# A change to a kernel

A Trainium2 kernel in raw Bass. Each change is traced through the code before it is run; then its result is given, and at the end why.

## The reference

~~~python
import numpy as np
import jax
import jax.numpy as jnp
def _softmax(x, axis=-1):
    return jax.nn.softmax(x, axis=axis)
def _gelu(x):
    return jax.nn.gelu(x, approximate=True)
def _silu(x):
    return jax.nn.silu(x)
def _sigmoid(x):
    return jax.nn.sigmoid(x)
def _layernorm(x, axis=-1, eps=1e-05):
    m = jnp.mean(x, axis=axis, keepdims=True)
    v = jnp.var(x, axis=axis, keepdims=True)
    return (x - m) / jnp.sqrt(v + eps)
def _scatter_add(tgt, idx, src, axis=0):
    return tgt.at[idx].add(src)
def _segment_sum(src, seg, n):
    return jax.ops.segment_sum(src, seg, n)
kernel_name = 'mk_adaln_d1_jaxref_r8_b6ec93'
def setup_inputs(seed: int=0):
    np.random.seed(seed)
    _w = jnp.asarray
    def _L0_attn_setup():
        import jax, jax.numpy as jnp
        import numpy as np
        EMB = 128
        NQ = 16
        NKV = 4
        D = 64
        B, S = (1, 256)
        ROPE_BASE = 10000.0
        def _rotary(t):
            d = t.shape[-1]
            inv_freq = 1.0 / ROPE_BASE ** (jnp.arange(0, d, 2, dtype=jnp.float32) / d)
            pos = jnp.arange(t.shape[1], dtype=jnp.float32)
            ang = pos[:, None] * inv_freq[None, :]
            cos = jnp.concatenate([jnp.cos(ang), jnp.cos(ang)], axis=-1)[None, :, None, :]
            sin = jnp.concatenate([jnp.sin(ang), jnp.sin(ang)], axis=-1)[None, :, None, :]
            x1, x2 = (t[..., :d // 2], t[..., d // 2:])
            t_rot = jnp.concatenate([-x2, x1], axis=-1)
            return t * cos + t_rot * sin
        key = jax.random.key(seed)
        ks = jax.random.split(key, 5)
        std = 0.02
        return {'x': jax.random.normal(ks[0], (B, S, EMB), jnp.float32), 'Wq': jax.random.normal(ks[1], (EMB, NQ * D), jnp.float32) * std, 'bq': jnp.zeros((NQ * D,), jnp.float32), 'Wk': jax.random.normal(ks[2], (EMB, NKV * D), jnp.float32) * std, 'bk': jnp.zeros((NKV * D,), jnp.float32), 'Wv': jax.random.normal(ks[3], (EMB, NKV * D), jnp.float32) * std, 'bv': jnp.zeros((NKV * D,), jnp.float32), 'Wo': jax.random.normal(ks[4], (NQ * D, EMB), jnp.float32) * std, 'bo': jnp.zeros((EMB,), jnp.float32)}
    _L0_attn_in = _L0_attn_setup()
    def _L0_ffn_setup():
        import jax, jax.numpy as jnp
        import numpy as np
        W_SCALE = 0.02
        TOP_K = 2
        key = jax.random.key(seed)
        ks = jax.random.split(key, 5)
        B, S, H, I, E = (2, 128, 128, 512, 8)
        return {'x': jax.random.normal(ks[0], (B, S, H), dtype=jnp.float32), 'gate': jax.random.normal(ks[1], (H, E), dtype=jnp.float32) * W_SCALE, 'experts_w1': jax.random.normal(ks[2], (E, H, I), dtype=jnp.float32) * W_SCALE, 'experts_w2': jax.random.normal(ks[3], (E, I, H), dtype=jnp.float32) * W_SCALE, 'experts_w3': jax.random.normal(ks[4], (E, H, I), dtype=jnp.float32) * W_SCALE}
    _L0_ffn_in = _L0_ffn_setup()
    _L0_c = _w((lambda *s: np.random.randn(*s).astype(np.float32) * 0.05)(1, 128))
    _L0_wmod = _w((lambda *s: np.random.randn(*s).astype(np.float32) * 0.05)(128, 6 * 128) * 128 ** (-0.5))
    _d = {'L0_attn_x': _L0_attn_in['x'], 'L0_attn_Wq': _L0_attn_in['Wq'], 'L0_attn_bq': _L0_attn_in['bq'], 'L0_attn_Wk': _L0_attn_in['Wk'], 'L0_attn_bk': _L0_attn_in['bk'], 'L0_attn_Wv': _L0_attn_in['Wv'], 'L0_attn_bv': _L0_attn_in['bv'], 'L0_attn_Wo': _L0_attn_in['Wo'], 'L0_attn_bo': _L0_attn_in['bo'], 'L0_ffn_gate': _L0_ffn_in['gate'], 'L0_ffn_experts_w1': _L0_ffn_in['experts_w1'], 'L0_ffn_experts_w2': _L0_ffn_in['experts_w2'], 'L0_ffn_experts_w3': _L0_ffn_in['experts_w3'], 'L0_c': _L0_c, 'L0_wmod': _L0_wmod}
    _x0 = _d['L0_attn_x']
    _d['L0_attn_x'] = jax.random.normal(jax.random.fold_in(jax.random.key(seed), 1), (1, 2048, 128), dtype=_x0.dtype)
    del _x0
    return _d
def reference(L0_attn_x, L0_attn_Wq, L0_attn_bq, L0_attn_Wk, L0_attn_bk, L0_attn_Wv, L0_attn_bv, L0_attn_Wo, L0_attn_bo, L0_ffn_gate, L0_ffn_experts_w1, L0_ffn_experts_w2, L0_ffn_experts_w3, L0_c, L0_wmod):
    def _L0_attn_ref(x, Wq, bq, Wk, bk, Wv, bv, Wo, bo):
        import jax, jax.numpy as jnp
        import numpy as np
        EMB = 128
        NQ = 16
        NKV = 4
        D = 64
        B, S = (1, 256)
        ROPE_BASE = 10000.0
        def _rotary(t):
            d = t.shape[-1]
            inv_freq = 1.0 / ROPE_BASE ** (jnp.arange(0, d, 2, dtype=jnp.float32) / d)
            pos = jnp.arange(t.shape[1], dtype=jnp.float32)
            ang = pos[:, None] * inv_freq[None, :]
            cos = jnp.concatenate([jnp.cos(ang), jnp.cos(ang)], axis=-1)[None, :, None, :]
            sin = jnp.concatenate([jnp.sin(ang), jnp.sin(ang)], axis=-1)[None, :, None, :]
            x1, x2 = (t[..., :d // 2], t[..., d // 2:])
            t_rot = jnp.concatenate([-x2, x1], axis=-1)
            return t * cos + t_rot * sin
        b, s, _ = x.shape
        g = NQ // NKV
        q = (x @ Wq + bq).reshape(b, s, NQ, D)
        k = (x @ Wk + bk).reshape(b, s, NKV, D)
        v = (x @ Wv + bv).reshape(b, s, NKV, D)
        q = _rotary(q)
        k = _rotary(k)
        qg = q.reshape(b, s, NKV, g, D)
        scale = 1.0 / jnp.sqrt(jnp.float32(D))
        logits = jnp.einsum('bqhgd,bkhd->bhgqk', qg, k) * scale
        causal = jnp.tril(jnp.ones((s, s), bool))
        logits = jnp.where(causal, logits, jnp.float32(-1e+30))
        w = jax.nn.softmax(logits, axis=-1)
        out = jnp.einsum('bhgqk,bkhd->bqhgd', w, v).reshape(b, s, NQ * D)
        return out @ Wo + bo
    def _L0_ffn_ref(x, gate, experts_w1, experts_w2, experts_w3):
        import jax, jax.numpy as jnp
        import numpy as np
        W_SCALE = 0.02
        TOP_K = 2
        E = experts_w1.shape[0]
        router_logits = jnp.einsum('bsh,he->bse', x, gate)
        routing_weights, selected = jax.lax.top_k(router_logits, TOP_K)
        routing_weights = jax.nn.softmax(routing_weights, axis=-1)
        onehot = jax.nn.one_hot(selected, E, dtype=x.dtype)
        tok_w = jnp.einsum('bsk,bske->bse', routing_weights, onehot)
        g = jnp.einsum('bsh,ehi->ebsi', x, experts_w1)
        u = jnp.einsum('bsh,ehi->ebsi', x, experts_w3)
        hid = jax.nn.silu(g) * u
        eo = jnp.einsum('ebsi,eih->ebsh', hid, experts_w2)
        out = jnp.einsum('ebsh,bse->bsh', eo, tok_w)
        return out
    x = L0_attn_x
    mod = (_silu(L0_c) @ L0_wmod).reshape(L0_c.shape[0], 6, 1, -1)
    sa, ca, ga, sb, cb, gb = (mod[:, 0], mod[:, 1], mod[:, 2], mod[:, 3], mod[:, 4], mod[:, 5])
    ga = (2 * (ga >= 0) - 1) * jnp.maximum(jnp.abs(ga), 0.25)
    gb = (2 * (gb >= 0) - 1) * jnp.maximum(jnp.abs(gb), 0.25)
    h = _layernorm(x, axis=-1) * (1 + ca) + sa
    x = x + ga * _L0_attn_ref(h, L0_attn_Wq, L0_attn_bq, L0_attn_Wk, L0_attn_bk, L0_attn_Wv, L0_attn_bv, L0_attn_Wo, L0_attn_bo)
    h = _layernorm(x, axis=-1) * (1 + cb) + sb
    x = x + gb * _L0_ffn_ref(h, L0_ffn_gate, L0_ffn_experts_w1, L0_ffn_experts_w2, L0_ffn_experts_w3)
    return x
_drawn_inputs = setup_inputs
def setup_inputs(seed=0):
    import zlib
    import numpy as np
    out = dict(_drawn_inputs(seed))
    spreads = {'L0_attn_bq': (0.0, 0.8),
     'L0_attn_bk': (0.0, 0.8),
     'L0_attn_bv': (0.0, 0.536),
     'L0_attn_bo': (0.0, 0.323)}
    factors = {'L0_attn_Wq': 8.0,
     'L0_attn_Wk': 8.0,
     'L0_attn_Wv': 8.0,
     'L0_attn_Wo': 3.813,
     'L0_ffn_gate': 8.0,
     'L0_ffn_experts_w1': 8.0,
     'L0_ffn_experts_w2': 8.0,
     'L0_ffn_experts_w3': 8.0}
    for name, (base, spread) in spreads.items():
        noise = np.random.default_rng([zlib.crc32(name.encode()), seed]).standard_normal(out[name].shape)
        drawn = base * np.exp(spread * noise) if base else spread * noise
        out[name] = jnp.asarray(drawn.astype(out[name].dtype))
    for name, factor in factors.items():
        out[name] = (out[name] * factor).astype(out[name].dtype)
    return out
~~~

## The kernel

This version passes the check below. Parts that the changes do not touch are left out, as marked.

~~~python
from contextlib import ExitStack
import numpy as np
import concourse.bass as bass
from concourse import mybir
ALU = mybir.AluOpType
ACT = mybir.ActivationFunctionType
AX = mybir.AxisListType
F32 = mybir.dt.float32
F32R = mybir.dt.float32r
BF16 = mybir.dt.bfloat16
P = 128
BANK = 512
HEAD = 64
HALF = HEAD // 2
# ... lines 15 to 17 left out
ROPE_BASE = 10000.0
def rotary_tables(tokens):
    inv_freq = (1.0 / np.float32(ROPE_BASE) ** (np.arange(0, HEAD, 2, dtype=np.float32) / np.float32(HEAD)))
# ... lines 21 to 32 stand in the diff
    }
def block_kernel(nc, x_in, Wq, bq, Wk, bk, Wv, bv, Wo, bo, gate, w1, w2, w3, c, wmod,
                 cos, sin, ident_in, causal_in, out):
    T, E = x_in.shape[1], x_in.shape[2]
    GROUPS = Wk.shape[1] // HEAD
    QH = Wq.shape[1] // HEAD // GROUPS
    PAIRS = QH // 2
    TILES = T // P
    QK = (QH + 1) * HEAD
    QKV = QK + HEAD
    NX, INNER = w1.shape[0], w1.shape[2]
    IT = INNER // P
    SLOT_TILES = 2 * TILES + NX
    SLOT_QUADS, Y_ROWS = 4, 8
    ROW = E + 4
    W_FIRST, W_STEP, FIRST, TOKEN = range(E, ROW)
    Y_SPACE = 3 * T + SLOT_TILES * P
# ... lines 50 to 55 stand in the diff
    assert E == P and SCALE == 0.125 and QH == 4
    PAIR_STEPS = range(CHUNKS * PAIRS)
    N_J = CHUNKS * PAIRS
# ... lines 59 to 107 left out
    before = np.cumsum([0.0] + [weight(x) for x in main])
# ... lines 109 to 112 left out
        before[k] = before[k - 1]
    def place(items, lo, hi):
        at = [begin[int(x)] + (x % 1) * (begin[int(x) + 1] - begin[int(x)]) for x in (lo, hi)]
# ... lines 116 to 141 left out
    last_pair = [
        place(diag_steps(5), 6.05, 6.1), place(tail_steps(5), 6.15, 6.5),
        place([("ln_stats", 0)], 6.54, 6.55), place([("ln_scale", 0)], 6.59, 6.6),
        place([("ln_turn", r) for r in range(CHUNKS - 1)], 6.66, 6.72),
        place([("router", 0)], 6.76, 6.78), place([("count", 0)], 6.9, 6.92),
        place([("send", t) for t in range(EARLY)], 6.95, 7.9), place([("weights", e) for e in range(EARLY_LOWS)], 7.2, 7.6),
        place(diag_steps(7), 8.01, 8.38), place(tail_steps(7)[:-1], 8.4, 9.0),
    ]
    def group_order(*more):
        return [y for items in ([(float(b), x) for b, x in zip(before, main) if x[0] != "gap"], [(begin[end], x) for x in pending],
# ... lines 152 to 158 stand in the diff
    for k in range(2 * TB + 2):
        i = TILES + k
# ... lines 161 to 166 stand in the diff
            maxima_first = maxima_first[n:]
    steps = of_group(lead_in, -1)
    placed = []
    for g in range(GROUPS):
        order = group_order(*(next_group if g < GROUPS - 1 else last_pair))
        at = [(p + g * begin[end], x) for (p, _), x in zip(order, of_group([x for _, x in order], g))]
# ... lines 173 to 211 left out
    with ExitStack() as ctx:
        def sb(name, shape, dt=F32):
            return ctx.enter_context(nc.sbuf_tensor(name, shape, dt))
        def sem(name):
            return ctx.enter_context(nc.semaphore(name))
        PS = ctx.enter_context(nc.psum_tensor("PS", [P, 8, BANK], F32))
        SCORES, RING, AV = 0, 2, 6
        ident = sb("ident", [P, P])
# ... lines 220 to 228 left out
        hT = in_lower(TILES, P)
        wqkv, bqkv = in_lower(GROUPS, QKV), in_lower(GROUPS, QKV)
        cos_sb, sin_sb = in_lower(TILES, HALF), in_lower(TILES, HEAD)
# ... lines 232 to 236 left out
        c_sb = sb("c_sb", [P, 1])
        ones = sb("ones", [P, HEAD])
        gate_sb = sb("gate_sb", [P, NX])
        modcol = sb("modcol", [P, 4])
        gates = sb("gates", [P, 2, E])
        XA = sb("XA", [P, TILES, E])
        stats = sb("stats", [P, TILES, 6])
        moments = sb("moments", [P, TILES, 2])
        rstd = sb("rstd", [P, TILES])
# ... lines 246 to 249 left out
        at = 0
# ... lines 251 to 268 left out
        inv_cols = sb("inv_cols", [P, BANK // 32])
# ... lines 270 to 273 left out
        X = full[:, 0].rearrange("p a b -> p (a b)").rearrange("p (i e) -> p i e", e=E)
        flat = full[:, :].rearrange("p q a b -> p (q a b)")
        normed = flat[:, 3 * TB * BANK:4 * TB * BANK].rearrange("p (i e) -> p i e", e=E)
        wmod_sb = full[:, 1].rearrange("p a b -> p (a b)")[:, 0:6 * E]
        causal = full[:, 2, 0, 0:2 * P].rearrange("p (a b) -> p a b", b=P)
# ... lines 279 to 296 left out
        rows_late = in_full(TB * ROW).rearrange("p (i e) -> p i e", e=ROW)
# ... lines 298 to 302 left out
        rows_early = lower[:, rows_early_at:rows_early_at + EARLY * ROW].rearrange("p (i e) -> p i e", e=ROW)
# ... lines 304 to 329 left out
        TABLES = [tables_of(lower[:, beats_at:hT_early_at]), tables_of(in_full(EARLY * NX * NX))]
# ... lines 331 to 336 left out
        mask16 = sb("mask16", [P, EARLY, NX], BF16)
        slot_of = sb("slot_of", [P, 2, TILES], mybir.dt.uint32)
        expert_of = sb("expert_of", [P, SLOT_TILES], mybir.dt.int32)
# ... lines 340 to 347 stand in the diff
        norm_transposed, hT_ready = sem("norm_transposed"), sem("hT_ready")
        q_scaled, masks_ready, modcol_ready = sem("q_scaled"), sem("masks_ready"), sem("modcol_ready")
        proj_added, pool_chain, rotated_ready, pool_added = (
            sem("proj_added"), sem("pool_chain"), sem("rotated_ready"), sem("pool_added"))
        ring_filled, ring_act, ring_dve, vector_chain = (
            sem("ring_filled"), sem("ring_act"), sem("ring_dve"), sem("vector_chain"))
        max_ready, scores_ready, probs_ready, pv_done = (
            sem("max_ready"), sem("scores_ready"), sem("probs_ready"), sem("pv_done"))
        diag_added, sum_ready, attn_ready = sem("diag_added"), sem("sum_ready"), sem("attn_ready")
        quad_added = sem("quad_added")
        pads_ready = sem("pads_ready")
        parts_ready, low_ready, q_max_ready = sem("parts_ready"), sem("low_ready"), sem("q_max_ready")
        router_filled, logits_ready, exp_logits = sem("router_filled"), sem("logits_ready"), sem("exp_logits")
        ld_w13 = [sem("ld_w13_%d" % e) for e in range(NX)]
        ld_w2 = sem("ld_w2")
        w_rounded, low_pool, low_dve = sem("w_rounded"), sem("low_pool"), sem("low_dve")
        out_added, late_filled, late_taken = sem("out_added"), sem("late_filled"), sem("late_taken")
        masks16_ready = sem("masks16_ready")
        numbered, blank_ready = sem("numbered"), sem("blank_ready")
        chosen, counted, slots_ready, owners_ready = (
            sem("chosen"), sem("counted"), sem("slots_ready"), sem("owners_ready"))
        cleared, scattered, fetched = sem("cleared"), sem("scattered"), [sem("fetched%d" % k) for k in range(SLOT_QUADS)]
        x_turned, x_scaled, x_rounded, x_split = sem("x_turned"), sem("x_scaled"), sem("x_rounded"), sem("x_split")
        gu_filled, silu_ready, hidden_ready = sem("gu_filled"), sem("silu_ready"), sem("hidden_ready")
        hidden_turned, hidden_copied = sem("hidden_turned"), sem("hidden_copied")
        y_filled, y_copied = sem("y_filled"), sem("y_copied")
        written = [sem("written%d" % k) for k in range(Y_ROWS)]
        back_ready, ld_y = sem("back_ready"), [sem("ld_y%d" % k) for k in range(CHUNKS)]
        y_added = sem("y_added")
# ... lines 377 to 382 stand in the diff
        TURN_BANK, LATE_BANK = AV, AV + 1
        assert LAST % 2 == 1
        POOL_LOWS, DVE_LOWS = range(EARLY_LOWS, NX - 2), range(NX - 2, NX)
        BATCH = [(range(EARLY), rows_early), (range(EARLY, TILES), rows_late)]
# ... lines 387 to 394 left out
        QUADS_OF_SLOTS = -(-SLOT_TILES // TB)
        def quad_tiles(n):
# ... lines 397 to 412 stand in the diff
            sp.wait_ge(q_max_ready, n.number["low"])
            def load_raw(e):
                for a, w in enumerate((w1, w3)):
                    sp.dma_start(raw[:, e, a, :], w[e]).then_inc(ld_w13[e], 16)
            for e in range(FIRST_RAW):
                load_raw(e)
            sp.wait_ge(slots_ready, 1)
            sp.wait_ge(owners_ready, 1)
            for e in range(FIRST_RAW, NEXT_RAW):
                load_raw(e)
            sp.wait_ge(scattered, 2 * EARLY * 16)
            for e in range(NEXT_RAW, NX):
                load_raw(e)
            sp.wait_ge(pv_done, n.number["pv"])
            sp.wait_ge(diag_added, n.number["diagsum"] // 2)
            sp.dma_start(w2_sb, w2.rearrange("x (t p) e -> p x t e", p=P)).then_inc(ld_w2, 16)
            def fetch(k):
                tiles = quad_tiles(k)
# ... lines 431 to 434 left out
            sp.wait_ge(ring_filled, n.slot_at["rowsum", LAST - 1] + 1)
            sp.wait_ge(pool_added, n.at["poolsum", LAST, 1, 1] + 1)
            for q in range(QUADS_OF_SLOTS):
                if q >= SLOT_QUADS:
                    sp.wait_ge(x_turned, q - SLOT_QUADS + 1)
                    sp.wait_ge(back_ready, q - SLOT_QUADS + 1)
                if q == EARLY_SLOTS // TB:
                    sp.wait_ge(scattered, 2 * TILES * 16)
                fetch(q)
            for k in range(Y_ROWS):
                sp.wait_ge(written[k], len(range(k, SLOT_TILES, Y_ROWS)) * 16)
# ... lines 446 to 450 left out
            for ch in range(CHUNKS):
                sp.wait_ge(y_added, ch + 1)
                sp.dma_start(out[0].rearrange("(i p) e -> p i e", p=P)[:, ch * TB:(ch + 1) * TB],
                             XA[:, ch * TB:(ch + 1) * TB]).then_inc(stored, 16)
            sp.wait_ge(stored, CHUNKS * 16)
        @block.gpsimd
        def _(pool):
# ... lines 458 to 462 left out
            nc.gpsimd.memset(k_split[:, :, 1, HEAD:HEAD + 1].bitcast(F32), 1.0)
            nc.gpsimd.memset(k_split[:, :, 1, HEAD + 1:P].bitcast(F32), 0.0)
            nc.gpsimd.memset(q_max[:, :, :, :, HEAD + 1:P].bitcast(F32), 0.0)
            for r in range(1, TB):
                nc.gpsimd.memset(diag[:, :, r, 0:r * P], 0.0)
            nc.gpsimd.memset(ones[:], 1.0).then_inc(pads_ready, 1)
            nc.gpsimd.iota(slot_of[:, 0, :].bitcast(mybir.dt.int32), [[P, TILES]], base=0, channel_multiplier=1)
            nc.gpsimd.iota(back_to[:].bitcast(mybir.dt.int32), [[P, SLOT_TILES]], base=2 * T, channel_multiplier=1)
            nc.gpsimd.iota(expert_of[:], [[1, SLOT_TILES]], base=0, channel_multiplier=0)
# ... lines 472 to 478 stand in the diff
                        rotary(x)
                    elif x[0] == "send":
                        send(x[1])
# ... lines 482 to 503 left out
                                                               diag[:, m, r + 1, r * P:BANK], ALU.add)
                        last.then_inc(pool_added, 1)
# ... lines 506 to 511 stand in the diff
                qk = qkv_sb[:, i % 2, :].rearrange("p (h n) -> p h n", n=HEAD)
                rc = rot_cos[:].rearrange("p (h n) -> p h n", n=HEAD)
                rs = rot_sin[:].rearrange("p (h n) -> p h n", n=HEAD)
                ro = rotated[:, i % 2].rearrange("p (h n) -> p h n", n=HEAD)
                halves = 2 * (QH + 1)
                link(nc.gpsimd.tensor_tensor(rot_cos[:].rearrange("p (h n) -> p h n", n=HALF),
                                             qkv_sb[:, i % 2, :].rearrange("p (h n) -> p h n", n=HALF),
                                             cos_sb[:, i:i + 1, :].broadcast_to([P, halves, HALF]), ALU.mult))
                for lo, hi in ((0, HALF), (HALF, HEAD)):
                    sn = sin_sb[:, i:i + 1, lo:hi].broadcast_to([P, QH + 1, HALF])
# ... lines 522 to 527 left out
            def send(t):
# ... lines 529 to 531 left out
                tiles, rows = BATCH[late]
                for choice in range(2):
                    nc.gpsimd.indirect_dma_start(sent.ap(), bass.IndirectOffsetOnAxis(ap=slot_of[:, choice, t:t + 1], axis=0),
                                                 rows[:, t - tiles[0], :], None).then_inc(scattered, 16)
# ... lines 536 to 540 left out
            def split_rows(q):
                width = len(quad_tiles(q)) * P
                pool.wait_ge(x_rounded, q + 1)
                nc.gpsimd.tensor_tensor(h_parts[:, q % 2, 1, 0:width], hT_full[:, q % 2, 0:width],
                                        h_parts[:, q % 2, 0, 0:width].bitcast(F32), ALU.subtract).then_inc(x_split, 1)
# ... lines 546 to 551 left out
            for k in range(SLOT_TILES):
                if k >= 2:
                    send_back(k - 2)
                if k == LATE_SEND:
                    for t in range(EARLY, TILES):
                        send(t)
                if quad_turn(k) is not None:
                    split_rows(quad_turn(k))
            send_back(SLOT_TILES - 2)
# ... lines 561 to 586 stand in the diff
                n_tiles = len(BATCH[batch][0])
                act.wait_ge(logits_ready, 1 + batch)
                nc.scalar.activation(tok_w[:, 0:n_tiles], logits[:, 0:n_tiles], ACT.Exp).then_inc(exp_logits, 1)
# ... lines 590 to 594 left out
            def ring_to(dst, key, width, shape=None):
# ... lines 596 to 630 left out
            def round_parts(x):
# ... lines 632 to 635 left out
                q = rotated[:, b % 2, 0:QH * HEAD].rearrange("p (h n) -> p h n", n=HEAD)
                k = rotated[:, b % 2, QH * HEAD:QK].unsqueeze(1).broadcast_to([P, 2, HEAD])
                nc.scalar.copy(q_split[:, b, :, 0, :], q)
                nc.scalar.copy(k_split[:, b, 0, :].rearrange("p (a n) -> p a n", a=2), k).then_inc(parts_ready, 1)
                nc.scalar.copy(q_max[:, ch % 2, b, :, 0:HEAD], q).then_inc(q_max_ready, 1)
            def walk():
# ... lines 642 to 647 stand in the diff
                        ring_to(QT[:, ch % 2, :, t * P:(t + 1) * P], ("q",) + x[1:], QH * P, QH)
                        ring_to(KT[:, :, key_at(x[1]):key_at(x[1]) + P], ("k",) + x[1:], 2 * P, 2)
                    elif x[0] == "qmax":
# ... lines 651 to 653 left out
                    elif x[0] == "ln_stats":
                        deviation(0)
                    elif x[0] == "ln_turn":
                        act.wait_ge(ring_filled, n.slot_at[x] + 1)
                        modulated(hT_early[:, x[1] * TB:(x[1] + 1) * TB, :], RING + n.slot_at[x] % RING_BANKS, 1)\
                            .then_inc(ring_act, 1)
                    elif x[0] == "router":
# ... lines 661 to 667 stand in the diff
            def turned_rows(q):
                width = len(quad_tiles(q)) * P
# ... lines 670 to 673 left out
                nc.scalar.activation(hT_full[:, q % 2, 0:width], PS[:, TURN_BANK, 0:width], ACT.Identity,
                                     bias=modcol[:, 2:3], scale=modcol[:, 3:4]).then_inc(x_scaled, 1)
                nc.scalar.activation(h_parts[:, q % 2, 0, 0:width], PS[:, TURN_BANK, 0:width], ACT.Identity,
# ... lines 677 to 683 left out
            for k in range(SLOT_TILES):
# ... lines 685 to 692 left out
                if k == LATE_TURN:
                    act.wait_ge(late_filled, 2)
                    modulated(hT_late, LATE_BANK, 1).then_inc(hT_ready, 1)
# ... lines 696 to 701 left out
        def _(dve):
# ... lines 703 to 707 left out
            def tile_stats(source, tiles):
                for i in tiles:
                    last = nc.vector.bn_stats(stats[:, i, :], source[:, i, :])
                link(last)
                for i in tiles:
                    last = nc.vector.bn_aggr(moments[:, i, :], stats[:, i, :])
                link(last)
            def variance(tiles):
                t = slice(tiles[0], tiles[-1] + 1)
                nc.vector.tensor_scalar(moments[:, t, 1], moments[:, t, 1], LN_EPS, None, ALU.add)\
                  .then_inc(var_ready, 1)
            def normalise(source, to, tiles, part):
                t = slice(tiles[0], tiles[-1] + 1)
                dve.wait_ge(std_ready, part)
                link(nc.vector.reciprocal(rstd[:, t], rstd[:, t]))
                for i in tiles:
                    last = nc.vector.tensor_scalar(to[:, i - tiles[0], 0:E], source[:, i, :], moments[:, i, 0:1],
                                                   rstd[:, i:i + 1], ALU.subtract, ALU.mult)
                    if i % TB == TB - 1:
# ... lines 727 to 732 stand in the diff
                    link(nc.vector.scalar_tensor_tensor(out=gate_abs[:], in0=gates[:], scalar=-1.0, in1=gates[:],
                                                        op0=ALU.mult, op1=ALU.max))
                    nc.vector.tensor_scalar(gate_abs[:], gate_abs[:], GATE_FLOOR, None, ALU.max)
                    link(nc.vector.tensor_scalar(gate_sign[:], ga_gb, 0.0, 2.0, ALU.is_ge, ALU.mult))
                    link(nc.vector.scalar_tensor_tensor(out=gates[:], in0=gate_sign[:], scalar=-1.0, in1=gate_abs[:],
                                                        op0=ALU.add, op1=ALU.mult))
                    nc.vector.memset(PS[:, AV + 1, :], 0.0)
                    link(nc.vector.tensor_tensor(gate_bo[:], gates[:, 0, :], bo_sb[:], ALU.mult))
                elif part == 1:
                    nc.vector.tensor_tensor(XA[:], X[:], gate_bo[:].unsqueeze(1).broadcast_to([P, TILES, E]), ALU.add)
                else:
                    for g in range(GROUPS):
# ... lines 745 to 763 stand in the diff
            vlinks = [0]
            def vlink(ins):
# ... lines 766 to 768 left out
            def step(x):
                def ring_wait(key):
# ... lines 771 to 777 stand in the diff
                    tile_stats(XA, range(EARLY))
                    variance(range(EARLY))
                    dve.wait_ge(pv_done, n.at["pv", LAST - N_J, CHUNKS - 1, TB - 1] + 1)
# ... lines 781 to 787 stand in the diff
                elif kind == "count":
                    weights(0)
                    bank = ring_wait(x)
                    early_places(PS[:, bank])
                elif kind == "weights":
                    weights_low(x[1])
                elif kind == "proj":
                    g, i = divmod(x[1], TILES)
# ... lines 796 to 803 left out
                elif kind == "low":
# ... lines 805 to 809 left out
                    nc.vector.tensor_tensor(k_split[:, b, 1, 0:HEAD], rotated[:, b % 2, QH * HEAD:QK],
                                            k_split[:, b, 0, 0:HEAD].bitcast(F32), ALU.subtract).then_inc(low_ready, 1)
                elif kind == "max":
# ... lines 813 to 815 left out
                    width = BANK if b < ch else (t + 1) * P
                    if ch == 0:
                        nc.vector.tensor_reduce(q_max[:, 0, t, 2 * (J % PAIRS) + m, HEAD:HEAD + 1],
                                                PS[:, bank, 0:width], AX.X, ALU.max, negate=True).then_inc(ring_dve, 1)
                    else:
                        nc.vector.reduce_max(part_max[:, t, b:b + 1], PS[:, bank, 0:width], AX.X).then_inc(ring_dve, 1)
# ... lines 822 to 889 left out
            dve.wait_ge(pads_ready, 1)
# ... lines 891 to 894 left out
            def tables():
# ... lines 896 to 901 left out
                nc.vector.tensor_scalar(ones16, causal16[:, 0, :], 0.0, 1.0, ALU.mult, ALU.add).then_inc(masks16_ready, 1)
# ... lines 903 to 922 left out
            def weights(batch):
                tiles, rows = BATCH[batch]
# ... lines 925 to 927 left out
                dve.wait_ge(exp_logits, 1 + batch)
# ... lines 929 to 940 left out
            def place_rows(batch, counts):
                tiles = BATCH[batch][0]
# ... lines 943 to 954 left out
                nc.vector.tensor_copy(slot_of[:, :, tiles[0]:tiles[-1] + 1], place_of[:, :, 0:nt]).then_inc(slots_ready, 1)
# ... lines 956 to 1002 left out
            def late_owners():
                tiles = range(EARLY_SLOTS, SLOT_TILES)
# ... lines 1005 to 1025 left out
            def addresses(q):
                dve.wait_ge(fetched[q % SLOT_QUADS], (q // SLOT_QUADS + 1) * 16)
                tiles = slice(quad_tiles(q)[0], quad_tiles(q)[-1] + 1)
# ... lines 1029 to 1033 left out
                nc.vector.scalar_tensor_tensor(out=back_to[:, tiles], in0=other[:, tiles], scalar=float(T), in1=tail[3],
                                               op0=ALU.mult, op1=ALU.add).then_inc(back_ready, 1)
            def y_out(k):
# ... lines 1037 to 1039 left out
                nc.vector.scalar_tensor_tensor(out=y_rows[:, k % Y_ROWS, :], in0=PS[:, y_bank(k), 0:E],
                                               scalar=weight_of[:, k:k + 1], in1=gates[:, 1, :],
                                               op0=ALU.mult, op1=ALU.mult).then_inc(y_copied, 1)
            def late(k):
                if k == LATE_OUT:
                    dve.wait_ge(late_filled, 1)
                    rows = XA[:, EARLY:TILES, :].rearrange("p a b -> p (a b)")
                    link(nc.vector.tensor_tensor(rows, rows, PS[:, LATE_BANK, :], ALU.add))
                    dve.sem_inc(late_taken, 1)
# ... lines 1049 to 1055 stand in the diff
                elif k == LATE_ROUTER + 1:
                    weights(1)
                elif k == LATE_COUNT:
# ... lines 1059 to 1080 left out
            for ch in range(CHUNKS):
                dve.wait_ge(ld_y[ch], 32)
                link(nc.vector.tensor_tensor(of_chunk(XA, ch), of_chunk(XA, ch), of_chunk(returned[:, 0], ch), ALU.add))
                nc.vector.tensor_tensor(of_chunk(XA, ch), of_chunk(XA, ch), of_chunk(returned[:, 1], ch), ALU.add)\
# ... lines 1085 to 1108 stand in the diff
                    known[id(s)] = value
                    pe.wait_ge(s, value)
            def step(x):
                def ring_bank(key):
                    k = n.slot_at[key]
                    if k >= RING_BANKS:
                        engine = n.engine_of[k - RING_BANKS]
                        need(ring_sem[engine], n.engine_of[:k - RING_BANKS + 1].count(engine))
                    return RING + k % RING_BANKS
                def taken(key):
                    if key in n.slot_at:
# ... lines 1120 to 1126 stand in the diff
                    i = x[1]
                    need(low_ready, n.at["low", i] + 1)
                    bank = ring_bank(("q", i))
                    for h in range(QH):
                        last = nc.tensor.transpose(PS[:, bank, h * P:(h + 1) * P],
                                                   q_split[:, i % TB, h].rearrange("p a b -> p (a b)").bitcast(F32),
                                                   ident[:])
                    last.then_inc(ring_filled, 1)
                    bank = ring_bank(("k", i))
                    for m in range(2):
                        last = nc.tensor.transpose(PS[:, bank, m * P:(m + 1) * P], k_split[:, i % TB, m].bitcast(F32),
                                                   ident[:])
# ... lines 1139 to 1144 stand in the diff
                    last_bank = b == ch
                    w = (t + 1) * P if last_bank else BANK
                    keys = key_at(J // N_J * TILES + b * TB)
# ... lines 1148 to 1153 left out
                elif kind == "qmax":
                    _, J, m = x
                    need(max_ready, n.at["maxed", J, m] + 1)
                    if ("low", J // PAIRS * TB + TB - 1) in n.at:
                        need(q_max_ready, n.at["low", J // PAIRS * TB + TB - 1] + 1)
                    bank = ring_bank(x)
                    for t in range(TB):
                        last = nc.tensor.transpose(PS[:, bank, t * P:(t + 1) * P],
                                                   q_max[:, J // PAIRS % 2, t, 2 * (J % PAIRS) + m, :].bitcast(F32),
                                                   ident[:])
                    last.then_inc(ring_filled, 1)
# ... lines 1165 to 1170 stand in the diff
                        need(probs_ready, k - SCORE_BANKS + 1)
                    keys = key_at(J // N_J * TILES + q * TB + r)
                    q0 = r * P if q == ch else 0
                    bank = SCORES + k % SCORE_BANKS
# ... lines 1175 to 1219 left out
                elif kind == "count":
                    need(masks16_ready, 1)
                    need(chosen, 1)
                    count(PS[:, ring_bank(x)], EARLY).then_inc(ring_filled, 1)
                elif kind == "out":
# ... lines 1225 to 1227 left out
                    for t in range(TB):
                        for j in range(PAIRS):
                            last = nc.tensor.matmul(PS[:, bank, t * P:(t + 1) * P], attnT[:, j, t * P:(t + 1) * P],
                                                    wo_sb[:, ch // CHUNKS, j, :],
                                                    start=(j == 0), stop=(j == PAIRS - 1))
                    last.then_inc(ring_filled, 1)
            def count(bank, nt):
# ... lines 1235 to 1237 left out
                for t in range(nt - 1):
                    last = nc.tensor.matmul(bank[:, (t + 1) * NX:nt * NX], ones16,
                                            mask16[:, t:t + 1, :].broadcast_to([P, nt - 1 - t, NX]),
# ... lines 1241 to 1247 stand in the diff
                pe.wait_ge(fetched[q % SLOT_QUADS], (q // SLOT_QUADS + 1) * 16)
                if q >= 1:
                    pe.wait_ge(x_rounded, q)
                for j, k in enumerate(quad_tiles(q)):
                    last = nc.tensor.transpose(PS[:, TURN_BANK, j * P:(j + 1) * P], slots[:, q % SLOT_QUADS * TB + j, 0:E], ident[:])
# ... lines 1253 to 1286 left out
            def late(k):
# ... lines 1288 to 1294 left out
                elif k == LATE_TURN:
                    pe.wait_ge(norm_ready, 2 * CHUNKS)
# ... lines 1297 to 1299 left out
                elif k == LATE_ROUTER:
                    pe.wait_ge(hT_ready, CHUNKS + 1)
# ... lines 1302 to 1315 left out
            pe.wait_ge(ring_act, n.engine_of.count("act"))
            pe.wait_ge(ring_dve, n.engine_of.count("dve"))
# ... lines 1318 to 1348 left out
    for i, (shape, dtype) in enumerate(_OUTS):
# ... lines 1350 to 1354 left out
~~~

## The check

Each version is built for the chip and then run in the instruction-level simulator with its race detector on. The run must end, and the outputs must be finite and agree with the reference within bounds. A version can fail by a data race, a semaphore race, a deadlock, NaN or inf, wrong values, a read of memory that it has not written, or a refusal by the build. The simulator fills memory that was never written with NaN and refuses most reads of bytes that still belong to an earlier tile.

## Change 1, to the kernel above

~~~diff
--- before.py
+++ after.py
@@ -21,12 +21,14 @@
     angle = np.arange(tokens, dtype=np.float32)[:, None] * inv_freq.astype(np.float32)[None, :]
     cos, sin = np.cos(angle).astype(np.float32), np.sin(angle).astype(np.float32)
     return cos, np.concatenate([-sin, sin], 1)
+def by_partition(table):
+    return np.ascontiguousarray(table.reshape(-1, P, table.shape[1]).transpose(1, 0, 2).reshape(P, -1))
 def constants(tokens):
     cos, sin = rotary_tables(tokens)
     row, col = np.arange(P)[:, None], np.arange(P)[None, :]
     return {
-        "k_cos": cos,
-        "k_sin": sin,
+        "k_cos": by_partition(cos),
+        "k_sin": by_partition(sin),
         "k_ident": np.eye(P, dtype=np.float32),
         "k_causal": np.stack([np.where(col <= row, 0.0, MASKED), np.where(row <= col, 0.0, MASKED)], 1)
         .astype(np.float32),
@@ -50,6 +52,7 @@
     TB = BANK // P
     SCORE_BANKS, RING_BANKS, KEY_SLOTS = 2, 4, 5
     CHUNKS = TILES // TB
+    LEAD = 2 * TB
     EARLY, EARLY_LOWS = TILES - TB, 3
     EARLY_SLOTS = (2 * EARLY * P - NX * (P - 1) + P - 1) // P // TB * TB
     SCALE = float(HEAD) ** -0.5
@@ -152,7 +155,7 @@
                                 *side, *more) for y in items]
     def of_group(order, g):
         per_group = {"proj": TILES, "low": TILES, "qk": TILES, "out": CHUNKS}
-        alone = ("modulation", "ln_stats", "ln_scale", "ln_turn", "router", "count", "send", "weights")
+        alone = ("modulation", "norm_x", "turn_x", "ln_stats", "ln_scale", "ln_turn", "router", "count", "send", "weights")
         return [x if x[0] in alone else (x[0], x[1] + g * per_group.get(x[0], N_J)) + x[2:] for x in order]
     lead_in = []
     maxima_first = max_steps(end) + [("qmax", end, 1)] + max_steps(end + 1) + [("qmax", end + 1, 1)]
@@ -161,6 +164,8 @@
         lead_in += [("proj", i)] * (k < 2 * TB) + [("low", i - 1)] * (0 < k <= 2 * TB) + [("qk", i - 2)] * (k > 1)
         if k % 2 and k // 2 in range(1, 4):
             lead_in.append(("modulation", k // 2 - 1))
+        if k == 2:
+            lead_in += [("norm_x", 0), ("turn_x", 2), ("turn_x", 3)]
         if k > TB + 1:
             n = len(maxima_first) // TB if k < 2 * TB + 1 else len(maxima_first)
             lead_in += maxima_first[:n]
@@ -340,8 +345,9 @@
         back_to = sb("back_to", [P, SLOT_TILES], mybir.dt.uint32)
         sent = nc.dram_tensor("sent", [SLOT_TILES * P, ROW], F32)
         made = nc.dram_tensor("made", [Y_SPACE, E], F32)
-        ld_x, ld_mod, ld_const, ld_attn = (
-            sem("ld_x"), sem("ld_mod"), sem("ld_const"), sem("ld_attn"))
+        ld_x, ld_c, ld_mod, ld_ident, ld_causal = (
+            [sem("ld_x0"), sem("ld_x1")], sem("ld_c"), sem("ld_mod"), sem("ld_ident"), sem("ld_causal"))
+        ld_const, ld_first, ld_attn = sem("ld_const"), sem("ld_first"), sem("ld_attn")
         dve_chain, silu_c_ready, mod_filled, mod_ready = (
             sem("dve_chain"), sem("silu_c_ready"), sem("mod_filled"), sem("mod_ready"))
         var_ready, std_ready, norm_ready = sem("var_ready"), sem("std_ready"), sem("norm_ready")
@@ -377,6 +383,7 @@
         stored = sem("stored")
         block = ctx.enter_context(nc.Block())
         POOL_OPS = 4
+        PROJECTIONS = ((Wq, bq, slice(0, QH * HEAD)), (Wk, bk, slice(QH * HEAD, QK)), (Wv, bv, slice(QK, QKV)))
         ring_sem = {"act": ring_act, "dve": ring_dve}
         n = Counts(steps)
         LAST = GROUPS * N_J - 1
@@ -397,16 +404,25 @@
             return range(n * TB, min((n + 1) * TB, SLOT_TILES))
         @block.sync
         def _(sp):
-            sp.dma_start(X[:], x_in[0].rearrange("(i p) e -> p i e", p=P)).then_inc(ld_x, 16)
+            def load_x(tiles, landed):
+                sp.dma_start(X[:, tiles], x_in[0].rearrange("(i p) e -> p i e", p=P)[:, tiles]).then_inc(landed, 16)
+            load_x(slice(0, LEAD), ld_x[0])
             sp.dma_start(wmod_sb[:], wmod).then_inc(ld_mod, 16)
-            sp.dma_start(c_sb[:], c.rearrange("a e -> e a")).then_inc(ld_mod, 16)
-            sp.dma_start(ident[:], ident_in).then_inc(ld_const, 16)
-            sp.dma_start(causal[:], causal_in).then_inc(ld_const, 16)
+            load_x(slice(LEAD, TILES), ld_x[1])
+            sp.dma_start(causal[:], causal_in).then_inc(ld_causal, 16)
             sp.dma_start(bo_sb[:], bo.partition_broadcast(P)).then_inc(ld_const, 16)
+            sp.dma_start(gate_sb[:], gate).then_inc(ld_const, 16)
             sp.dma_start(wo_sb[:], Wo.rearrange("(g j p) e -> p g j e", p=P, j=PAIRS))\
               .then_inc(ld_const, 16)
-            sp.dma_start(gate_sb[:], gate).then_inc(ld_const, 16)
+            for w, b, at in PROJECTIONS:
+                width = at.stop - at.start
+                sp.dma_start(wqkv[:, 1:GROUPS, at], w.rearrange("e (g n) -> e g n", g=GROUPS)[:, 1:GROUPS]).then_inc(ld_attn, 16)
+                sp.dma_start(bqkv[:, 1:GROUPS, at], b[width:GROUPS * width].rearrange("(g n) -> g n", n=width)
+                             .partition_broadcast(P)).then_inc(ld_attn, 16)
+            sp.dma_start(cos_sb[:, LEAD:TILES], cos.rearrange("p (i d) -> p i d", d=HALF)[:, LEAD:TILES]).then_inc(ld_attn, 16)
+            sp.dma_start(sin_sb[:, LEAD:TILES], sin.rearrange("p (i d) -> p i d", d=HEAD)[:, LEAD:TILES]).then_inc(ld_attn, 16)
             sp.wait_ge(blank_ready, 1)
+            sp.wait_ge(ld_attn, 128)
             sp.dma_start(sent.ap().rearrange("(k p) e -> p k e", p=P),
                          blank[:]).then_inc(cleared, 16)
             sp.wait_ge(low_ready, n.number["low"])
@@ -472,7 +488,7 @@
             nc.gpsimd.memset(blank[:, :, 0:TOKEN], 0.0).then_inc(numbered, 1)
             pool.wait_ge(numbered, 1)
             nc.gpsimd.tensor_copy(blank[:, :, TOKEN], back_to[:].bitcast(mybir.dt.int32)).then_inc(blank_ready, 1)
-            pool.wait_ge(ld_attn, 128)
+            pool.wait_ge(ld_first, 128)
             def walk():
                 for x in n.order:
                     if x[0] == "proj":
@@ -506,6 +522,8 @@
             def rotary(x):
                 i = x[1] % TILES
                 pool.wait_ge(proj_added, n.at[x] + 1)
+                if n.at[x] == LEAD:
+                    pool.wait_ge(ld_attn, 128)
                 if n.at[x] >= 2:
                     pool.wait_ge(low_ready, n.at[x] - 1)
                     pool.wait_ge(q_max_ready, n.at[x] - 1)
@@ -561,26 +579,36 @@
             send_back(SLOT_TILES - 1)
         @block.scalar
         def _(act):
-            for w, b, at in ((Wq, bq, slice(0, QH * HEAD)), (Wk, bk, slice(QH * HEAD, QK)), (Wv, bv, slice(QK, QKV))):
-                act.dma_start(wqkv[:, 0:GROUPS, at], w.rearrange("e (g n) -> e g n", g=GROUPS)).then_inc(ld_attn, 16)
-                act.dma_start(bqkv[:, 0:GROUPS, at], b.rearrange("(g n) -> g n", g=GROUPS).partition_broadcast(P))\
-                   .then_inc(ld_attn, 16)
-            act.dma_start(cos_sb[:], cos.rearrange("(i p) d -> p i d", p=P)).then_inc(ld_attn, 16)
-            act.dma_start(sin_sb[:], sin.rearrange("(i p) d -> p i d", p=P)).then_inc(ld_attn, 16)
-            act.wait_ge(ld_mod, 32)
+            act.dma_start(c_sb[:], c.rearrange("a e -> e a")).then_inc(ld_c, 16)
+            act.dma_start(ident[:], ident_in).then_inc(ld_ident, 16)
+            for w, b, at in PROJECTIONS:
+                width = at.stop - at.start
+                act.dma_start(wqkv[:, 0, at], w[:, 0:width]).then_inc(ld_first, 16)
+                act.dma_start(bqkv[:, 0, at], b[0:width].partition_broadcast(P)).then_inc(ld_first, 16)
+            act.dma_start(cos_sb[:, 0:LEAD], cos.rearrange("p (i d) -> p i d", d=HALF)[:, 0:LEAD]).then_inc(ld_first, 16)
+            act.dma_start(sin_sb[:, 0:LEAD], sin.rearrange("p (i d) -> p i d", d=HEAD)[:, 0:LEAD]).then_inc(ld_first, 16)
+            act.wait_ge(ld_c, 16)
             nc.scalar.activation(silu_c[:], c_sb[:, 0:1].broadcast_to([P, P]), ACT.Silu).then_inc(silu_c_ready, 1)
-            act.wait_ge(var_ready, 1)
-            nc.scalar.activation(rstd[:], moments[:, :, 1], ACT.Sqrt).then_inc(std_ready, 1)
+            act.wait_ge(pads_ready, 1)
+            nc.scalar.activation(inv_cols[:, 0:1], ones[:, 0:1], ACT.Sqrt)
+            def deviation_of_x(batch):
+                t = slice(batch * LEAD, (batch + 1) * LEAD)
+                act.wait_ge(var_ready, 1 + batch)
+                nc.scalar.activation(rstd[:, t], moments[:, t, 1], ACT.Sqrt).then_inc(std_ready, 1)
+            deviation_of_x(0)
             act.wait_ge(modcol_ready, 1)
             def modulated(to, bank, k):
                 return nc.scalar.activation(to.rearrange("p a b -> p (a b)"), PS[:, bank, :], ACT.Identity,
                                             bias=modcol[:, 2 * k:2 * k + 1], scale=modcol[:, 2 * k + 1:2 * k + 2])
-            for r in range(CHUNKS):
+            def modulated_x(r):
                 act.wait_ge(norm_transposed, r + 1)
-                modulated(hT[:, r * TB:(r + 1) * TB, :], r, 0).then_inc(hT_ready, 1)
+                modulated(hT[:, r * TB:(r + 1) * TB, :], r % SCORE_BANKS, 0).then_inc(hT_ready, 1)
+            for r in range(LEAD // TB):
+                modulated_x(r)
+            deviation_of_x(1)
             def deviation(batch):
                 tiles = BATCH[batch][0]
-                act.wait_ge(var_ready, 2 + batch)
+                act.wait_ge(var_ready, 3 + batch)
                 nc.scalar.activation(rstd[:, tiles[0]:tiles[-1] + 1], moments[:, tiles[0]:tiles[-1] + 1, 1], ACT.Sqrt)\
                   .then_inc(std_ready, 1)
             def exp_of_logits(batch):
@@ -642,6 +670,8 @@
                 for x in n.order:
                     if x[0] == "low":
                         round_parts(x)
+                    elif x[0] == "turn_x":
+                        modulated_x(x[1])
                     elif x[0] == "qk":
                         i = x[1] % TILES
                         ch, t = divmod(i, TB)
@@ -661,7 +691,6 @@
                         exp_of_logits(0)
                     elif x[0] == "weights":
                         weights_rounded(x[1])
-            act.wait_ge(pads_ready, 1)
             walk()
             for e in range(EARLY_LOWS, NX):
                 weights_rounded(e)
@@ -727,6 +756,10 @@
                         last.then_inc(norm_ready, 1)
             def modulation(part):
                 if part == 0:
+                    dve.wait_ge(ld_const, 48)
+                    dve.wait_ge(ld_attn, 128)
+                    scale_queries(slice(1, GROUPS))
+                    dve.wait_ge(q_scaled, 2)
                     dve.wait_ge(mod_filled, 2)
                     ga_gb = PS[:, AV:AV + 2, 2 * E:3 * E]
                     link(nc.vector.tensor_copy(gates[:], ga_gb))
@@ -745,19 +778,25 @@
                         last = nc.vector.tensor_tensor(wo_sb[:, g], wo_sb[:, g],
                                                        gates[:, 0:1, :].broadcast_to([P, PAIRS, E]), ALU.mult)
                     last.then_inc(mod_ready, 1)
-            dve.wait_ge(ld_x, 16)
-            tile_stats(X, range(TILES))
-            variance(range(TILES))
+            def scale_queries(groups):
+                for t in (wqkv, bqkv):
+                    q_cols = t[:, groups, 0:QH * HEAD]
+                    last = nc.vector.tensor_scalar(q_cols, q_cols, SCALE, None, ALU.mult)
+                last.then_inc(q_scaled, 1)
+            dve.wait_ge(ld_x[0], 16)
+            tile_stats(X, range(LEAD))
+            variance(range(LEAD))
             dve.wait_ge(mod_filled, 1)
             nc.vector.tensor_copy(modcol[:, 0:4:2], PS[:, 5, 0:4:2])
             nc.vector.tensor_scalar(modcol[:, 1:4:2], PS[:, 5, 1:4:2], 1.0, None, ALU.add).then_inc(modcol_ready, 1)
-            normalise(X, normed, range(TILES), 1)
-            dve.wait_ge(ld_attn, 128)
-            for t in (wqkv, bqkv):
-                q_cols = t[:, 0:GROUPS, 0:QH * HEAD]
-                last = nc.vector.tensor_scalar(q_cols, q_cols, SCALE, None, ALU.mult)
-            last.then_inc(q_scaled, 1)
-            dve.wait_ge(ld_const, 80)
+            normalise(X, normed, range(LEAD), 1)
+            dve.wait_ge(ld_first, 128)
+            scale_queries(slice(0, 1))
+            dve.wait_ge(ld_x[1], 16)
+            tile_stats(X, range(LEAD, TILES))
+            variance(range(LEAD, TILES))
+            dve.wait_ge(ld_ident, 16)
+            dve.wait_ge(ld_causal, 16)
             nc.vector.tensor_copy(ident16[:], ident[:])
             nc.vector.tensor_copy(causal16[:], causal[:]).then_inc(masks_ready, 1)
             dve.wait_ge(q_scaled, 1)
@@ -771,7 +810,9 @@
                     dve.wait_ge(ring_filled, n.slot_at[key] + 1)
                     return RING + n.slot_at[key] % RING_BANKS
                 kind = x[0]
-                if kind == "modulation":
+                if kind == "norm_x":
+                    normalise(X, normed, range(LEAD, TILES), 2)
+                elif kind == "modulation":
                     modulation(x[1])
                 elif kind == "ln_stats":
                     dve.wait_ge(ring_dve, n.emptied(("out", GROUPS * CHUNKS - 2))[1])
@@ -781,7 +822,7 @@
                     dve.wait_ge(ring_filled, n.slot_at["k", GROUPS * TILES - 1] + 1)
                     tables()
                 elif kind == "ln_scale":
-                    normalise(XA, rows_early, range(EARLY), 2)
+                    normalise(XA, rows_early, range(EARLY), 3)
                 elif kind == "router":
                     bank = ring_wait(x)
                     ranks(0, PS[:, bank, 0:EARLY * NX], ring_dve)
@@ -1049,7 +1090,7 @@
                     tile_stats(XA, range(EARLY, TILES))
                     variance(range(EARLY, TILES))
                 elif k == LATE_OUT + 1:
-                    normalise(XA, rows_late, range(EARLY, TILES), 3)
+                    normalise(XA, rows_late, range(EARLY, TILES), 4)
                 elif k == LATE_ROUTER:
                     dve.wait_ge(late_filled, 3)
                     ranks(1, PS[:, LATE_BANK, 0:TB * NX], late_taken)
@@ -1085,24 +1126,27 @@
                   .then_inc(y_added, 1)
         @block.tensor
         def _(pe):
-            pe.wait_ge(ld_mod, 32)
+            pe.wait_ge(ld_mod, 16)
             pe.wait_ge(silu_c_ready, 1)
             for col, m in enumerate((0, 1, 3, 4)):
                 last = nc.tensor.matmul(PS[:, 5, col:col + 1], wmod_sb[:, m * E:(m + 1) * E], silu_c[:, 0:1],
                                         start=True, stop=True)
             last.then_inc(mod_filled, 1)
+            pe.wait_ge(ld_ident, 16)
+            def turn_x(r):
+                pe.wait_ge(norm_ready, r + 1)
+                if r >= SCORE_BANKS:
+                    pe.wait_ge(hT_ready, r - SCORE_BANKS + 1)
+                for t in range(TB):
+                    last = nc.tensor.transpose(PS[:, r % SCORE_BANKS, t * P:(t + 1) * P], normed[:, r * TB + t, :], ident[:])
+                last.then_inc(norm_transposed, 1)
+            for r in range(LEAD // TB):
+                turn_x(r)
             for m in range(2):
                 last = nc.tensor.matmul(PS[:, AV + m, 0:3 * E], silu_c[:], wmod_sb[:, 3 * m * E:3 * (m + 1) * E],
                                         start=True, stop=True)
             last.then_inc(mod_filled, 1)
-            pe.wait_ge(ld_const, 80)
-            for r in range(CHUNKS):
-                pe.wait_ge(norm_ready, r + 1)
-                for t in range(TB):
-                    last = nc.tensor.transpose(PS[:, r, t * P:(t + 1) * P], normed[:, r * TB + t, :], ident[:])
-                last.then_inc(norm_transposed, 1)
-            pe.wait_ge(hT_ready, CHUNKS)
-            pe.wait_ge(masks_ready, 1)
+            pe.wait_ge(modcol_ready, 1)
             known = {}
             def need(s, value):
                 if known.get(id(s), 0) < value:
@@ -1120,7 +1164,11 @@
                         engine, count = n.emptied(key)
                         need(ring_sem[engine], count)
                 kind = x[0]
-                if kind == "proj":
+                if kind == "turn_x":
+                    turn_x(x[1])
+                elif kind == "proj":
+                    need(hT_ready, x[1] % TILES // TB + 1)
+                    need(q_scaled, 1 + (x[1] >= TILES))
                     nc.tensor.matmul(PS[:, ring_bank(x), 0:QKV], hT[:, x[1] % TILES, :],
                                      wqkv[:, x[1] // TILES, :], start=True, stop=True).then_inc(ring_filled, 1)
                 elif kind == "qk":
@@ -1139,6 +1187,7 @@
                     last.then_inc(ring_filled, 1)
                 elif kind == "max":
                     _, J, m, t, b = x
+                    need(masks_ready, 1)
                     taken(("k", J // PAIRS * TB + t))
                     ch, h = J % N_J // PAIRS, 2 * (J % PAIRS) + m
                     bank = ring_bank(x)
@@ -1165,6 +1214,7 @@
                 elif kind == "s":
                     _, J, q, r, m = x
                     ch, h, k = local(J), 2 * (J % PAIRS) + m, n.at[x]
+                    need(hT_ready, CHUNKS)
                     taken(("k", J // PAIRS * TB + TB - 1))
                     taken(("qmax", J, m))
                     if k >= SCORE_BANKS:
@@ -1241,7 +1291,6 @@
                                             start=False, stop=(t == nt - 2))
                 return last
             pe.wait_ge(pads_ready, 1)
-            pe.wait_ge(q_scaled, 1)
             for x in n.order:
                 step(x)
             def turn_rows(q):
~~~

### Trace

1. The hunks, in order.
 - `by_partition` relays the tables `k_cos` and `k_sin` as [128, 16·width].
 - `LEAD = 2 * TB` = 8.
 - `alone` gains `norm_x` and `turn_x`; at k = 2 the lead-in gains `("norm_x", 0), ("turn_x", 2), ("turn_x", 3)`.
 - Load semaphores are split: `ld_x` becomes two, with new `ld_c`, `ld_ident`, `ld_causal` and `ld_first`.
 - `PROJECTIONS` is named. The SP loads X in halves and loads groups 1..3 plus tables 8..15 on `ld_attn`.
 - Pool waits `ld_first`, and `ld_attn` at rotary 8.
 - ACT loads c, ident, group 0 and tables 0..7; a Sqrt into `inv_cols` is added; deviation is split in two; modulation goes to banks `r % 2`.
 - DVE splits statistics, normalisation and query scaling; the later parts become 3 and 4.
 - PE gets `turn_x`, waits `modcol_ready`, and replaces the global waits by `need` in proj, max and s.

2. Tables. Cos is [2048, 32], reshaped to [16, 128, 32], transposed to [128, 16, 32], then made [128, 512]. The load's `rearrange("p (i d) -> p i d", d=HALF)` gives row i·128+p at [p, i], the same element as the old `"(i p) d -> p i d"`. Sin does the same with width 64. The host code that declares the inputs is left out.

3. DMA counts. `ld_first`: three projections times two, plus two tables, is 8·16 = 128, and the waiters ask 128. `ld_attn`: the SP issues 6 + 2, again 128. `ld_const`: bo, gate and wo give 48, and `dve.wait_ge(ld_const, 48)` asks 48. `ld_x[0]`, `ld_x[1]`, `ld_mod`, `ld_c`, `ld_ident` and `ld_causal` carry one DMA each and are waited at 16. The Trainium skill page on DMA warns that with several DMAs in flight on one semaphore only their full count says that data has landed; every shown wait on these load semaphores asks for the full total.

4. Weight slices. For q, width is 256: `w[:, 0:256]` goes to group 0, and `[:, 1:GROUPS]` of the (g n) view goes to groups 1..3. Bias `b[256:1024]` viewed with n = 256 gives three rows. For k and v width is 64, and 64..256 gives three rows. The shapes match `wqkv[:, 1:GROUPS, at]`, and the halves are disjoint.

5. Statistics and deviation. `var_ready` goes 1 (tiles 0..7), 2 (8..15), 3 (early), 4 (late). ACT waits `1 + batch`, then `3 + batch`. `std_ready` reaches 1, 2, 3, 4, and `normalise` uses parts 1, 2, 3, 4. `norm_ready` rises once per four tiles: 1, 2 before the walk, 3, 4 in `norm_x`, and 3 more for early plus 1 for late, giving 8 = `2 * CHUNKS`, which the late turn still waits for.
 Does ACT overwrite `rstd` while DVE reads it? `deviation_of_x(1)` writes 8..15, DVE's first part reads 0..7. The early deviation follows `var_ready` 3, which DVE raises after both x normalisations.

6. Start-up, run by hand. PE waits `ld_mod` 16 and `silu_c_ready`, fills four columns of bank 5, and raises `mod_filled` 1. DVE copies them and raises `modcol_ready`, then waits `std_ready` 1, which ACT gives after `var_ready` 1 and `pads_ready`. `pads_ready` comes from Pool's opening memsets, whose last is `ones`; five Pool lines before them are left out. DVE raises `norm_ready` 1, 2. PE turns r = 0, 1 into banks 0, 1. ACT modulates them: `hT_ready` 1, 2. DVE waits `ld_first`, scales group 0 and raises `var_ready` 2, so ACT's second deviation runs. PE fills banks 6 and 7: `mod_filled` 2. No cycle appears.

7. Lead-in. Could `turn_x` wait for something behind it? The order is: k=0 proj 0; k=1 proj 1, low 0; k=2 proj 2, low 1, qk 0, norm_x, turn_x 2, turn_x 3; k=3 proj 3, low 2, qk 1, modulation 0.
 PE turn_x(2) asks `norm_ready` 3. DVE reaches `norm_x` after proj 2 and low 1. Low 1 depends on Pool's rotary 1 and ACT's rounding, both earlier steps. ACT reaches `modulated_x(2)` after copying q and k of tile 0, which PE has already issued. Turn 3 asks `hT_ready` 2, raised before the walk. The later ring slots need only earlier evacuations. The order closes without a cycle.

8. Banks. Turn 2 reuses bank 0 after `hT_ready >= 1`, turn 3 reuses bank 1 after `hT_ready >= 2`, so ACT's reads are over. The PSUM page of the Trainium skill makes a shared bank and quadrant between engines an error; these waits separate them. Ring banks are 2..5. Transposes no longer touch 2 and 3. Bank 5 holds the columns DVE copied, and `pe.wait_ge(modcol_ready, 1)` stands before the walk. Scores also use banks 0 and 1; `need(hT_ready, CHUNKS)` in `s` holds them until all four modulations have read.

9. Memory of `full`. `normed` is now live during the walk. `X` is quarter 0, `wmod_sb` quarter 1, `causal` part of quarter 2, `normed` quarter 3. If probabilities land there, their matmul comes after `hT_ready` 4, which follows PE's reads of `normed`. The causal copy is ordered by `need(masks_ready, 1)` in `max`, and maxima begin at k = 6, before any `s`. The SP's raw loads wait for every low step. Some aliases of `full` are left out.

10. Projection reads. Proj 0 needs `hT_ready` 1, proj 7 needs 2, proj 8 needs 3, proj 15 needs 4, proj 16 needs 1. `q_scaled` is needed at 1, and at 2 from x = 16. The second increment is in `modulation(0)`, at k = 3, after `ld_attn` 128. DVE's own bias reads of later groups follow `dve.wait_ge(q_scaled, 2)`. The k and v columns of group 0 are covered because DVE waited `ld_first` before raising `q_scaled` 1.
 Pool's rotary 8 has `n.at` = 8 = `LEAD` and waits `ld_attn`; later groups follow it.

11. Lost `ld_const` wait on PE. `wo_sb` is scaled by DVE in modulation(2), after its `ld_const` wait. Does PE read `gate_sb` unordered? The router step lies far into the walk, behind steps that use ring slots released by DVE after modulation(0), so `ring_dve` carries the order. X tiles 8..15 are read after `ld_x[1]`, before modulation(1).

12. The new Sqrt reads `ones` after `pads_ready` and writes `inv_cols[:, 0:1]` without an increment. Could a later writer race with it? ACT is strict FIFO by the Trainium skill's TensorE page, and the next ACT instruction increments `std_ready`, which DVE waits for. The real `inv_cols` writes are left out, but belong to attention sums much later.

13. Other engines on new kinds. The printed steps are `elif` chains, so an unhandled kind falls through, as `ln_turn` does on DVE. `Counts` is left out.

14. Weighing. No fault was found. The riskiest access is the reuse of banks 0 and 1 and of `normed` inside the walk; it is closed by `pe.wait_ge(hT_ready, r - SCORE_BANKS + 1)` and `need(hT_ready, CHUNKS)`. The remaining risk lies in left-out aliases and in `Counts`. The forecast is a pass.

Verdict before the run: it passes the check (chance of passing: 87 in 100).

### Result

The version produced NaN or inf.

~~~text
NonfiniteError: PS has 65536 nan elements, 100%
~~~

## Why change 1 failed

Another version passed the same check. Against the failing version:

~~~diff
--- before.py
+++ after.py
@@ -811,7 +811,7 @@
                     return RING + n.slot_at[key] % RING_BANKS
                 kind = x[0]
                 if kind == "norm_x":
-                    normalise(X, normed, range(LEAD, TILES), 2)
+                    normalise(X, normed[:, LEAD:TILES], range(LEAD, TILES), 2)
                 elif kind == "modulation":
                     modulation(x[1])
                 elif kind == "ln_stats":
~~~

`normalise` writes its result at an index relative to its first tile: `to[:, i - tiles[0], 0:E]`. The new step calls `normalise(X, normed, range(LEAD, TILES), 2)`, so with `tiles[0]` = 8 the tiles 8..15 go into slots 0..7 of `normed`. Slots 8..15 are never written by any printed line.

PE reads by absolute tile: `normed[:, r * TB + t, :]`. For `r` = 2 that is slots 8..11, for `r` = 3 slots 12..15. The simulator fills unwritten memory with NaN, so the transposes put NaN in PSUM. One turn fills 128 partitions × 4 × 128 columns = 65536 elements, the number in the message with 100% NaN. The message names only `PS`; that it is the turn with `r` = 2 into bank 0 is likely, being the first such read.

The repair passes `normed[:, LEAD:TILES]`, so relative index 0 is slot 8 and writer and reader agree. It cures the fault. The rule is the code's own indexing; the NaN is the simulator's fill.

A chip would be harmed too, though not run: the code alone shows that the normalised rows of tiles 8..15 never reach the slots PE turns, so `hT` for those tokens would come from whatever those bytes hold.

The trace in hindsight. Step 5 is where the fault was missed. Its counts are right. It matched the parts of `normalise` to `std_ready` and counted `norm_ready`, but never evaluated the destination `to[:, i - tiles[0], 0:E]`, printed in the kernel. Putting 8 for `tiles[0]` gives slots 0..7, against PE's `normed[:, r * TB + t, :]` at 8..15. The calls for `rows_early` and `rows_late` show the convention: each buffer starts at its batch's first tile, whereas `normed` covers all sixteen.

Step 9 treated `normed` as a region with a lifetime and never asked which slots were filled. Step 7 checked that `turn_x(2)` is released by `norm_ready` 3, which orders the read but says nothing of the address. Step 14 carried both over: it found no fault, and it called the reuse of banks 0 and 1 and of `normed` closed by two waits, which order accesses but fill no slots.

Step 3 holds: `ld_x[0]`, `ld_x[1]` and the rest carry one DMA each, and the totals 128, 128 and 48 are right. Step 8's bank ordering is consistent with the printed waits.

To carry over. When one call over all tiles is split into batches, substitute the second batch's first tile into the callee's destination index and compare it with the reader's index; a satisfied semaphore shows when the read happens, not that its bytes were written.
